# A change to a kernel

A Trainium2 kernel in raw Bass. Each change is traced through the code before it is run; then its result is given, and at the end why.

## The inputs

From the reference program:

~~~python
kernel_name = 'mk_gnn_resnorm_d4_gnn_r64_39b743'
~~~

The reference program's inputs, by name, type and shape:

~~~text
x: float32 [50000, 128]
src: int32 [25000]
dst: int32 [25000]
edge_weight: float32 [25000]
edge_weight1: float32 [25000, 1]
L0_gnn_W_edge: float32 [257, 128]
L0_gnn_b_edge: float32 [128]
L0_gnn_W_node: float32 [256, 128]
L0_gnn_b_node: float32 [128]
L1_gnn_q_w0: float32 [128, 128]
L1_gnn_q_b0: float32 [128]
L1_gnn_k_w0: float32 [128, 128]
L1_gnn_k_b0: float32 [128]
L1_gnn_v_w0: float32 [128, 128]
L1_gnn_v_b0: float32 [128]
L1_gnn_s_w0: float32 [128, 128]
L1_gnn_s_b0: float32 [128]
L1_gnn_q_w1: float32 [128, 128]
L1_gnn_q_b1: float32 [128]
L1_gnn_k_w1: float32 [128, 128]
L1_gnn_k_b1: float32 [128]
L1_gnn_v_w1: float32 [128, 128]
L1_gnn_v_b1: float32 [128]
L1_gnn_s_w1: float32 [128, 128]
L1_gnn_s_b1: float32 [128]
L2_gnn_W_l: float32 [128, 128]
L2_gnn_b_l: float32 [128]
L2_gnn_W_r: float32 [128, 128]
L2_gnn_b_r: float32 [128]
L2_gnn_W_e: float32 [1, 128]
L2_gnn_att: float32 [4, 32]
L2_gnn_bias: float32 [128]
L2_gnn_ln_w: float32 [128]
L2_gnn_ln_b: float32 [128]
L3_gnn_W: float32 [128, 128]
~~~

## The kernel

This version passes the check below. Parts that the changes do not touch are left out, as marked.

~~~python
from contextlib import ExitStack
import concourse.bass as bass
from concourse import mybir
from concourse.alu_op_type import AluOpType as ALU
F32 = mybir.dt.float32
BF16 = mybir.dt.bfloat16
I32 = mybir.dt.int32
U8 = mybir.dt.uint8
ACT = mybir.ActivationFunctionType
AX_X = mybir.AxisListType.X
P = 128
NODES, EDGES = 50000, 25000
TILE = 512
# ... lines 14 to 72 left out
def setup(nc, io, h):
    with ExitStack() as ctx:
        ctx.enter_context(nc.cleanup_on_exit())
        sem = lambda name: nc.alloc_semaphore("i_" + name)
        sb = lambda name, shape, dt=F32: ctx.enter_context(nc.sbuf_tensor("i_" + name, shape, dt))
        bank = lambda name: ctx.enter_context(nc.psum_tensor("i_" + name, [P, TILE], F32))
# ... lines 79 to 102 left out
        psw, psm, psr, psc, psy = (bank(n) for n in ("psw", "psm", "psr", "psc", "psy"))
        psb = [bank(f"psb{k}") for k in range(2)]
# ... lines 105 to 345 left out
def norm_sum(nc, dve, g, a, b, sq, var, sq_ready, var_ready, rstd_ready):
    dve.wait_ge(sq_ready, g.n + 1)
    wait(dve, rstd_ready, g.n - 1)
    nc.vector.tensor_reduce(var[:, g.slot, 4 * a:4 * b], by_row(sq[:, a:b, :].rearrange("p b n -> p (b n)")),
                            AX_X, ALU.add).then_inc(var_ready, 1)
def norm_scale(nc, act, h, g, a, b, var, lnv, rstd, var_ready, lnv_ready, rstd_ready, out_ready):
    act.wait_ge(var_ready, g.n + 1)
    wait(act, rstd_ready, g.n)
    nc.scalar.activation(lnv[:, 4 * a:4 * b], var[:, g.slot, 4 * a:4 * b], ACT.Ln, bias=h.eps[:, :],
# ... lines 355 to 357 left out
    nc.scalar.activation(rstd[:, g.slot, 4 * a:4 * b], lnv[:, 4 * a:4 * b], ACT.Exp,
# ... lines 359 to 391 left out
def layer0(nc, io, h):
    with ExitStack() as ctx:
        ctx.enter_context(nc.cleanup_on_exit())
        sem = lambda name: nc.alloc_semaphore("e_" + name)
        sb = lambda name, shape, dt=F32: ctx.enter_context(nc.sbuf_tensor(name, shape, dt))
# ... lines 397 to 404 left out
        cen, sq = sb("cen", [P, cen_slots, 3, TILE]), sb("sq", [P, 3, TILE])
        var, lnv, rstd = sb("var", [P, 2, 12]), sb("lnv", [P, 12]), sb("rstd", [P, 2, 12])
# ... lines 407 to 519 left out
        def _(act):
# ... lines 521 to 525 left out
            def step(t):
# ... lines 527 to 534 left out
                if g2:
# ... lines 536 to 540 left out
                    nc.scalar.activation(sq[:, a2:b2, :], cen[:, g2.at(cen_slots), a2:b2, :],
# ... lines 542 to 549 left out
                if g3:
                    norm_scale(nc, act, h, g3, a3, b3, var, lnv, rstd, var_ready, lnv_ready, rstd_ready, out_ready)
# ... lines 552 to 569 left out
        def _(dve):
            nc.vector.memset(erow[:, :, :], 0.0).then_inc(erow_zero, 1)
            def step(t):
# ... lines 573 to 600 left out
                if g2:
                    norm_sum(nc, dve, g2, a2, b2, sq, var, sq_ready, var_ready, rstd_ready)
                if g3:
# ... lines 604 to 609 left out
                    if b3 == 3:
                        nc.vector.tensor_tensor(rstd[:, g3.slot, 8:12], rstd[:, g3.slot, 8:12],
                                                h.ends[:, bass.ds(4 * e.n, 4)], ALU.mult).then_inc(masked, 1)
                        dve.wait_ge(masked, e.n + 1)
                    scale = rstd[:, g3.slot, 4 * a3:4 * b3].rearrange("p (b o) -> p b o", o=1).to_broadcast(
# ... lines 615 to 642 left out
def conv(nc, io, h, layer):
    with ExitStack() as ctx:
# ... lines 645 to 647 left out
        sb = lambda name, shape, dt=F32: ctx.enter_context(nc.sbuf_tensor(tag + name, shape, dt))
        bank = lambda name: ctx.enter_context(nc.psum_tensor(tag + name, [P, TILE], F32))
# ... lines 650 to 671 left out
        sq = sb("sq", [P, 3, TILE]) if layer else None
        var, lnv, rstd = sb("var", [P, 2, 12]), sb("lnv", [P, 12]), sb("rstd", [P, 2, 12])
        psT = [bank(f"psT{k}") for k in range(2)]
        psQ, psV, psA = bank("psQ"), bank("psV"), bank("psA")
        psE = [bank(f"psE{k}") for k in range(3)]
# ... lines 677 to 842 left out
        def _(act):
# ... lines 844 to 852 left out
            def scale_rows(t, g, a, b, first, end):
                act.wait_ge(rstd_ready, g.n + 1)
                free_of_stores(act, t, g, a, b, node_stored, edge_stored)
                for j in range(max(first, 4 * a), min(end, 4 * b)):
                    ins = nc.scalar.activation(quarters(xo[:, g.slot, j // 4, :])[j % 4],
                                               quarters(pre[:, g.slot, j // 4, :])[j % 4], ACT.Copy,
                                               scale=rstd[:, g.slot, j:j + 1])
                return ins
            def step(t):
# ... lines 862 to 876 left out
                if layer and g:
# ... lines 878 to 882 left out
                    nc.scalar.activation(sq[:, a:b, :], pre[:, g.slot, a:b, :], ACT.Square).then_inc(sq_ready, 1)
# ... lines 884 to 903 left out
                if layer and g:
                    norm_scale(nc, act, h, g, a, b, var, lnv, rstd, var_ready, lnv_ready, rstd_ready, out_ready)
# ... lines 906 to 922 left out
        def _(dve):
# ... lines 924 to 947 left out
            def step(t):
# ... lines 949 to 976 left out
                if layer and g:
                    norm_sum(nc, dve, g, a, b, sq, var, sq_ready, var_ready, rstd_ready)
# ... lines 979 to 1023 left out
def layer2(nc, io, h):
    with ExitStack() as ctx:
        ctx.enter_context(nc.cleanup_on_exit())
        sem = lambda name: nc.alloc_semaphore("g_" + name)
        sb = lambda name, shape, dt=F32: ctx.enter_context(nc.sbuf_tensor("g_" + name, shape, dt))
# ... lines 1029 to 1057 left out
        drop, expo, both = sb("drop", [P, chunk]), sb("expo", [P, 3, chunk]), sb("both", [P, chunk])
# ... lines 1059 to 1355 left out
        def _(dve):
# ... lines 1357 to 1365 left out
            def sums(var, sq, ready):
                nc.vector.tensor_reduce(var, by_row(sq.rearrange("p b n -> p (b n)")),
# ... lines 1368 to 1470 left out
                if is_tile(g1):
                    wait(dve, n1n_ready, g1)
                    wait(dve, sq1_ready, g1)
                    dve.wait_ge(en_ready, g1 + 1)
                    dve.wait_ge(node_landed[g1 % 4], 16 * (g1 // 4 + 1))
                    nc.vector.tensor_tensor(pre1[:, 0:2, :], psP[:, :, :], xn[:, g1 % 4, :, :],
                                            ALU.add).then_inc(pre1n_ready, 1)
                if is_tile(e1):
                    wait(dve, n1e_ready, e1)
                    wait(dve, sq1_ready, g1)
                    dve.wait_ge(ee_ready, e1 + 1)
                    dve.wait_ge(x2e_landed[e1 % 4], 16 * (e1 // 4 + 1))
                    nc.vector.tensor_tensor(pre1[:, 2, :], psU[:, 0, :], x2e[:, e1 % 4, :],
                                            ALU.add).then_inc(pre1e_ready, 1)
                if is_tile(e0):
                    v = values[:, e0 % ring, :, :]
                    dve.wait_ge(summed, e0 + 1)
                    wait(dve, ge_ready, e0 - 1)
                    nc.vector.tensor_tensor_scan(agg[:, e0 % 2, :], share[:, e0 % 2, 0, :], v[:, 0, :],
                                                 0.0 if e0 == 0 else agg[:, 1 - e0 % 2, TILE - 1:TILE],
                                                 ALU.mult, ALU.add).then_inc(agg_ready, 1)
                if now:
                    dve.wait_ge(v_kept, c + 1)
                    dve.wait_ge(ew_landed[c % 2], 16 * (c // 2 + 1))
                    wait(dve, z_added, c)
                    nc.vector.scalar_tensor_tensor(out=zw[:, :], in0=ew[:, c % 2, :], scalar=h.col("w_e"),
                                                   in1=values[:, c % ring, 0, :], op0=ALU.mult,
                                                   op1=ALU.add).then_inc(zw_ready, 1)
                if s1 is not None:
                    maximum_between_chunks(s1)
                if now:
                    dve.wait_ge(z_ready, c + 1)
                    dve.wait_ge(v_kept, c + 1)
                    wait(dve, zsl_ready, c)
                    nc.vector.scalar_tensor_tensor(out=low[:, :], in0=psZ[:, 0, :], scalar=h.b_self[:, :],
                                                   in1=values[:, c % ring, 1, :], op0=ALU.add,
                                                   op1=ALU.add).then_inc(low_ready, 1)
                    dve.wait_ge(z_ready, c + 1)
                    dve.wait_ge(zw_ready, c + 1)
                    wait(dve, zl_ready, c)
                    nc.vector.scalar_tensor_tensor(out=z[:, :], in0=psZ[:, 0, :], scalar=h.col("b_r"), in1=zw[:, :],
                                                   op0=ALU.add, op1=ALU.add).then_inc(z_added, 1)
                if s2 is not None:
                    sum_between_chunks(s2)
                if s1 is not None:
                    exponents(s1)
                if is_tile(g2):
                    wait(dve, node_stored[g2 % 2], 16 * (g2 // 2))
                    dve.wait_ge(fn_ready, g2 + 1)
                    nc.vector.tensor_tensor(pre2[:, g2 % 2, 0:2, :], psP[:, :, :], xn[:, g2 % 4, :, :],
                                            ALU.add).then_inc(pre2n_ready, 1)
                if is_group(g1):
                    dve.wait_ge(sq1_ready, g1 + 1)
                    wait(dve, lnv1_ready, g1)
                    sums(var1[:, 4 * a:4 * b], sq1[:, a:b, :], var1_ready)
                if now:
                    dve.wait_ge(low_ready, c + 1)
                    wait(dve, a_ready, c)
                    nc.vector.scalar_tensor_tensor(out=zsl[:, :], in0=low[:, :], scalar=0.2, in1=low[:, :],
                                                   op0=ALU.mult, op1=ALU.max).then_inc(zsl_ready, 1)
                    dve.wait_ge(z_added, c + 1)
                    wait(dve, a_ready, c)
                    nc.vector.scalar_tensor_tensor(out=zl[:, :], in0=z[:, :], scalar=0.2, in1=z[:, :],
                                                   op0=ALU.mult, op1=ALU.max).then_inc(zl_ready, 1)
                if s2 is not None:
                    weights(s2)
                if is_tile(e2):
                    wait(dve, edge_stored[e2 % 2], 16 * (e2 // 2))
                    dve.wait_ge(fe_ready, e2 + 1)
                    nc.vector.tensor_tensor(pre2[:, g2 % 2, 2, :], psU[:, 0, :], x2e[:, e2 % 4, :],
                                            ALU.add).then_inc(pre2e_ready, 1)
def layer3(nc, io, h):
    with ExitStack() as ctx:
        ctx.enter_context(nc.cleanup_on_exit())
        sem = lambda name: nc.alloc_semaphore("f_" + name)
        sb = lambda name, shape, dt=F32: ctx.enter_context(nc.sbuf_tensor("f_" + name, shape, dt))
        bank = lambda name: ctx.enter_context(nc.psum_tensor("f_" + name, [P, TILE], F32))
        table = io["x3"]
        in_slots, cont_slots, pair_slots = 8, 4, 4
        pairs = (STEPS + 1) // 2
# ... lines 1551 to 1561 stand in the diff
        pair_landed, pair_stored = [[sem(f"{n}{s}") for s in range(pair_slots)] for n in ("pair_landed", "pair_stored")]
        (scattered, sqn_ready, varn_ready, lnvn_ready, rstdn_ready, x4_ready, sqe_ready, vare_ready, lnve_ready,
         rstde_ready, xs_ready, xr_ready, turned, red_ready, y_ready, relu_ready, e_ready, pre_ready, sq_ready,
         var_ready, lnv_ready, rstd_ready, out_ready) = map(sem, (
             "scattered", "sqn_ready", "varn_ready", "lnvn_ready", "rstdn_ready", "x4_ready", "sqe_ready", "vare_ready",
             "lnve_ready", "rstde_ready", "xs_ready", "xr_ready", "turned", "red_ready", "y_ready", "relu_ready",
             "e_ready", "pre_ready", "sq_ready", "var_ready", "lnv_ready", "rstd_ready", "out_ready"))
        block = ctx.enter_context(nc.Block())
        ends = STEPS + 7
        is_pair = lambda k: 0 <= k < pairs
        per_row = lambda columns, n: columns.rearrange("p (b o) -> p b o", o=1).to_broadcast([P, n, P])
        def tiles_of(k):
            return 2 if 2 * k + 1 < STEPS else 1
        def flat(ap):
            return ap.rearrange("p t b n -> p (t b n)")
        def stores_of(s):
            return 16 * sum(tiles_of(k) for k in range(s, pairs, pair_slots))
        def loads_to(k):
            return 16 * sum(tiles_of(i) for i in range(k % pair_slots, k + 1, pair_slots))
        @block.gpsimd
        def _(pool):
            for n in range(STEPS):
                wait(pool, src_landed[n % in_slots], 64 * (n // in_slots))
                for j in range(4):
                    pool.indirect_dma_start(out=quarters(rows[:, n, :])[j], out_offset=None, in_=table,
                                            in_offset=edge_index(h.src_row, n, j)).then_inc(src_landed[n % in_slots], 16)
            for s in range(pair_slots):
                pool.wait_ge(pair_stored[s], stores_of(s))
            for n in range(STEPS):
                pool.wait_ge(out_ready, n + 1)
                for j in range(4):
                    pool.indirect_dma_start(out=io["out"], out_offset=edge_index(h.end_i, n, j),
                                            in_=quarters(rows[:, n, :])[j], in_offset=None,
                                            bounds_check=NODE_ROWS - 1, oob_is_err=False).then_inc(scattered, 16)
            pool.wait_ge(scattered, 64 * STEPS)
        @block.sync
        def _(sp):
            def load_pair(k):
                s = k % pair_slots
                wait(sp, pair_stored[s], 16 * 2 * (k // pair_slots))
                for t in range(tiles_of(k)):
                    sp.dma_start(xn[:, s, t, :, :], node_rows(table, 2 * k + t)).then_inc(pair_landed[s], 16)
            def load_edges(n):
                s = n % in_slots
                wait(sp, sq_ready, n - in_slots + 1)
                wait(sp, out_ready, n - in_slots + 1)
                sp.dma_start(by_row(x3r[:, s, :]), edge_rows(table, n)).then_inc(x3_landed[s], 16)
                wait(sp, red_ready, n - cont_slots + 1)
                sp.dma_start(cont[:, n % cont_slots, :], h.cont_flat[:, n * TILE:(n + 1) * TILE].to_broadcast([P, TILE])
                             ).then_inc(cont_landed[n % cont_slots], 16)
            load_pair(0)
            load_edges(0)
            for c in range(STEPS + 1):
                if is_pair(c + 1):
                    load_pair(c + 1)
                if c + 1 < STEPS:
                    load_edges(c + 1)
                if is_pair(c - 1):
                    s = (c - 1) % pair_slots
                    sp.wait_ge(x4_ready, c)
                    for t in range(tiles_of(c - 1)):
                        sp.dma_start(node_rows(io["out"], 2 * (c - 1) + t), xn[:, s, t, :, :]).then_inc(pair_stored[s], 16)
            for s in range(pair_slots):
                sp.wait_ge(pair_stored[s], stores_of(s))
        @block.tensor
        def _(pe):
            for c in range(ends):
                e1, e2, e3 = c - 1, c - 2, c - 3
                if is_tile(e1):
                    pe.wait_ge(xs_ready, e1 + 1)
                    wait(pe, red_ready, e1 - 1)
                    for o, x in zip(quarters(psT[e1 % 2]), quarters(rows[:, e1, :])):
                        ins = nc.tensor.transpose(o, x, h.w["ident"][:, :])
                    ins.then_inc(turned, 1)
                if is_tile(e2):
                    pe.wait_ge(red_ready, e2 + 1)
                    wait(pe, relu_ready, e2 - 1)
                    nc.tensor.matmul(psY[e2 % 2][:, :], h.w["w3t"][:, :], red[:, e2 % 2, :],
                                     start=True, stop=True).then_inc(y_ready, 1)
                if is_tile(e3):
# ... lines 1642 to 1647 left out
        def _(act):
            nc.scalar.preload_act_table_set(LN_EXP)
            for c in range(ends):
                e0, e1, e3, e5, e6 = c, c - 1, c - 3, c - 5, c - 6
                if is_tile(e0):
# ... lines 1653 to 1656 left out
                    nc.scalar.activation(sqe[:, 0, :], rows[:, e0, :], ACT.Square)
                    nc.scalar.activation(sqe[:, 1, :], x3r[:, s, :], ACT.Square).then_inc(sqe_ready, 1)
# ... lines 1659 to 1664 left out
                if is_tile(e1):
                    act.wait_ge(vare_ready, e1 + 1)
                    nc.scalar.activation(lnve[:, :], vare[:, :], ACT.Ln, bias=h.eps[:, :],
# ... lines 1668 to 1670 left out
                    nc.scalar.activation(rstde[:, :], lnve[:, :], ACT.Exp, scale=-0.5).then_inc(rstde_ready, 1)
                if is_pair(c - 1):
                    n = 8 * tiles_of(c - 1)
                    act.wait_ge(varn_ready, c)
                    nc.scalar.activation(lnvn[:, 0:n], varn[:, 0:n], ACT.Ln, bias=h.eps4[:, :],
# ... lines 1676 to 1678 left out
                    nc.scalar.activation(rstdn[:, 0:n], lnvn[:, 0:n], ACT.Exp, scale=-0.5).then_inc(rstdn_ready, 1)
# ... lines 1680 to 1683 left out
                if is_tile(e5):
                    act.wait_ge(pre_ready, e5 + 1)
                    wait(act, var_ready, e5)
                    nc.scalar.activation(sq[:, :], x3r[:, e5 % in_slots, :], ACT.Square).then_inc(sq_ready, 1)
                if is_tile(e6):
                    act.wait_ge(var_ready, e6 + 1)
                    nc.scalar.activation(lnv[:, :], var[:, :], ACT.Ln, bias=h.eps[:, :],
# ... lines 1691 to 1693 left out
                    nc.scalar.activation(rstd[:, :], lnv[:, :], ACT.Exp, scale=-0.5).then_inc(rstd_ready, 1)
        @block.vector
        def _(dve):
            for c in range(ends):
                e1, e2, e4, e6 = c - 1, c - 2, c - 4, c - 6
                if is_tile(e1):
                    dve.wait_ge(sqe_ready, e1 + 1)
                    wait(dve, lnve_ready, e1)
                    nc.vector.tensor_reduce(vare[:, :], by_row(sqe[:, :, :].rearrange("p t n -> p (t n)")),
                                            AX_X, ALU.add).then_inc(vare_ready, 1)
                if is_pair(c - 1):
# ... lines 1705 to 1707 left out
                    nc.vector.tensor_reduce(varn[:, 0:8 * n], by_row(flat(sqn[:, 0:n, :, :])), AX_X,
                                            ALU.add).then_inc(varn_ready, 1)
                if is_tile(e6):
                    dve.wait_ge(sq_ready, e6 + 1)
                    wait(dve, lnv_ready, e6)
                    nc.vector.tensor_reduce(var[:, :], by_row(sq[:, :]), AX_X, ALU.add).then_inc(var_ready, 1)
# ... lines 1714 to 1721 left out
                if is_tile(e1):
                    s = e1 % in_slots
                    dve.wait_ge(rstde_ready, e1 + 1)
                    nc.vector.tensor_tensor(by_row(rows[:, e1, :]), by_row(rows[:, e1, :]), per_row(rstde[:, 0:4], 4),
                                            ALU.mult).then_inc(xs_ready, 1)
                    nc.vector.scalar_tensor_tensor(out=by_row(x3r[:, s, :]), in0=by_row(x3r[:, s, :]), scalar=2.0,
                                                   in1=per_row(rstde[:, 4:8], 4), op0=ALU.mult,
                                                   op1=ALU.mult).then_inc(xr_ready, 1)
                if is_pair(c - 1):
                    s, n = (c - 1) % pair_slots, tiles_of(c - 1)
                    dve.wait_ge(rstdn_ready, c)
                    nc.vector.tensor_tensor(by_row(flat(xn[:, s, 0:n, :, :])), by_row(flat(xn[:, s, 0:n, :, :])),
                                            per_row(rstdn[:, 0:8 * n], 8 * n), ALU.mult).then_inc(x4_ready, 1)
# ... lines 1735 to 1739 left out
                if is_tile(e6):
                    dve.wait_ge(rstd_ready, e6 + 1)
                    wait(dve, turned, e6 + 1)
                    nc.vector.tensor_tensor(by_row(rows[:, e6, :]), by_row(x3r[:, e6 % in_slots, :]),
                                            per_row(rstd[:, :], 4), ALU.mult).then_inc(out_ready, 1)
def build(nc, io):
    with ExitStack() as ctx:
        sb = lambda name, shape, dt=F32: ctx.enter_context(nc.sbuf_tensor(name, shape, dt))
# ... lines 1748 to 1845 left out
~~~

## The check

Each version is built for the chip and then run in the instruction-level simulator with its race detector on. The run must end, and the outputs must be finite and agree with the reference within bounds. A version can fail by a data race, a semaphore race, a deadlock, NaN or inf, wrong values, a read of memory that it has not written, or a refusal by the build. The simulator fills memory that was never written with NaN and refuses most reads of bytes that still belong to an earlier tile. The race detector takes semaphore waits and drains, with what follows from them, as order. Queue order serves between TensorE's matmuls and transposes, except in the row-tile case below; on another engine it does not order a compute instruction's write after an earlier compute instruction's read, whatever the distance. It also counts as data races, when nothing orders them, two engines on one PSUM bank and 32-partition quadrant, reads included; two matmuls from different row tiles of one tiling mode into one bank and quadrant; and two Pool instructions in which different Q7 cores both read or both write the same 16 partitions, the cores being counted from each operand's start partition. A wait on an engine's compute instruction covers its earlier compute instructions. Most reads of SBUF or PSUM bytes last written under another tensor's name are refused, padding included.

## Change 1, to the kernel above

~~~diff
--- before.py
+++ after.py
@@ -1551,11 +1551,13 @@
         rows = sb("rows", [P, STEPS, TILE])
         x3r, cont = sb("x3r", [P, in_slots, TILE]), sb("cont", [P, cont_slots, TILE], U8)
         xn, sqn = sb("xn", [P, pair_slots, 2, 2, TILE]), sb("sqn", [P, 2, 2, TILE])
-        varn, lnvn, rstdn = (sb(n, [P, 16]) for n in ("varn", "lnvn", "rstdn"))
-        sqe, vare, lnve, rstde = sb("sqe", [P, 2, TILE]), sb("vare", [P, 8]), sb("lnve", [P, 8]), sb("rstde", [P, 8])
+        varn, lnvn = (sb(n, [P, 16]) for n in ("varn", "lnvn"))
+        sqe, vare, lnve = sb("sqe", [P, 2, TILE]), sb("vare", [P, 8]), sb("lnve", [P, 8])
         red, reluT = sb("red", [P, 2, TILE]), sb("reluT", [P, 2, TILE])
-        sq, var, lnv, rstd = sb("sq", [P, TILE]), sb("var", [P, 4]), sb("lnv", [P, 4]), sb("rstd", [P, 4])
+        sq, var, lnv = sb("sq", [P, TILE]), sb("var", [P, 4]), sb("lnv", [P, 4])
         psT, psY, psE = ([bank(f"{n}{k}") for k in range(2)] for n in ("psT", "psY", "psE"))
+        node_factors, edge_factors = bank("node_factors"), bank("edge_factors")
+        rstdn, rstde, rstd = node_factors[:, 0:16], edge_factors[:, 0:8], edge_factors[:, 8:12]
         x3_landed = [sem(f"x3_landed{s}") for s in range(in_slots)]
         src_landed = [sem(f"src_landed{s}") for s in range(in_slots)]
         cont_landed = [sem(f"cont_landed{s}") for s in range(cont_slots)]
~~~

### Trace

1. The diff has one hunk, in `layer3`.
- `rstdn` [P,16], `rstde` [P,8] and `rstd` [P,4] leave their SBUF allocations.
- Two new PSUM tensors are made by `bank`, each [128, 512] fp32: `node_factors` and `edge_factors`.
- `rstdn` becomes `node_factors[:, 0:16]`. `rstde` becomes `edge_factors[:, 0:8]` and `rstd` becomes `edge_factors[:, 8:12]`.
- No instruction, wait or semaphore changes.

2. PSUM space. `psT`, `psY` and `psE` take 2 banks each, so 6. The two new tensors hold 512 × 4 B = 2 KiB per partition each, which gives 8 banks of 8. It fits exactly.

3. Operand legality. ScalarE writes fp32 into PSUM through the three `ACT.Exp` lines, a 4-byte dtype, at byte offsets 0 and 32. The VectorE readers each take one PSUM tensor input: the other input is `rows`, `x3r` or `xn`, all in SBUF. GpSimd and the DMAs name none of the three factors. Each read follows a wait on its writer: `rstde_ready`, `rstdn_ready`, `rstd_ready`. Columns 0:8 and 8:12 are written under the name `f_edge_factors` before they are read.

4. The rule for shared banks. The Trainium skill, "PSUM — Partial Sum Buffer", states that two engines on one bank and quadrant collide even on disjoint columns. The check counts such a pair as a data race unless waits order it. All factors cover 128 partitions, so every quadrant is involved.

5. `node_factors`. ScalarE writes `rstdn[:, 0:n]` in trip c and raises `rstdn_ready` to c. VectorE reads after `dve.wait_ge(rstdn_ready, c)`. The next write, in trip c+1, follows `act.wait_ge(varn_ready, c+1)`. That value comes from the `varn` reduce of VectorE trip c+1, which stands after the `x4_ready` multiply of trip c. A wait on an engine's compute instruction covers its earlier compute instructions, so write and read alternate. For a last pair of one tile both sides use 0:8.

6. `edge_factors`, accesses per trip c.
- ScalarE: We(c) writes `rstde` for e1 = c−1, and later Wr(c) writes `rstd` for e6 = c−6.
- VectorE, in order: the `vare` reduce, the `varn` reduce, the `var` reduce for e6, lines 1714–1721, two reads Re(c) of `rstde[:, 0:4]` and `rstde[:, 4:8]`, the `xn` multiply, lines 1735–1739, and Rr(c) of `rstd`.

7. Trips 1 to 5. `is_tile(e6)` is false for e6 = −5 to −1, so only `rstde` is touched. Re(c) waits for `rstde_ready` ≥ c. We(c+1) follows `act.wait_ge(vare_ready, e1 + 1)` = c+1, raised by the first VectorE instruction of trip c+1, which comes after Re(c). These trips are ordered.

8. Is Rr(c) ordered with We? Rr(c) waits for `rstd_ready` ≥ c−5, raised by Wr(c), which follows We(c) on ScalarE and so covers it. We(c+1) needs `vare_ready` ≥ c+1, which covers Rr(c). Both directions close.

9. Is Wr(c) ordered with Re(c)? Take c = 6, with e1 = 5 and e6 = 0.
- Re(6) follows `dve.wait_ge(rstde_ready, 6)`. That covers We(6), which stands before Wr(6), so it does not place Wr(6) first.
- For the reverse order, ScalarE would need `xr_ready` ≥ 6, or a later VectorE count of trip 6.
- ScalarE's printed waits before Wr(6): `vare_ready` ≥ 6 and `varn_ready` ≥ 6 come from reduces ahead of Re(6).
- `act.wait_ge(var_ready, e6 + 1)` = 1 comes from the `var` reduce of trip 6, also ahead of Re(6).
- `act.wait_ge(pre_ready, e5 + 1)` = 2, with e5 = 1. The VectorE index list has e4 = c−4, so tile 1 under e4 falls in trip 5. The increment itself is not printed.
- None of the printed waits reaches Re(6). ScalarE can write columns 8:12 while VectorE reads columns 0:8 of the same bank.

10. Indirect chains. The e3 work on ScalarE for tile 3 rests on `y_ready` ≥ 4. That matmul waits for `red_ready` ≥ 4, and the transpose ahead of it on TensorE, for tile 4, waits for `xs_ready` ≥ 5, which is the first read of Re(5). The chain stops one trip short of Re(6).

11. Lines 1668–1670, 1676–1678, 1680–1683, 1691–1693 and 1714–1721 are left out and hold further waits; their contents are not assumed here.

12. Middle and last trips. At c = 20, Re waits for `rstde_ready` ≥ 20 and Wr for `var_ready` ≥ 15, with the same gap. It recurs through c = STEPS, the last trip where e1 is a tile. In trips STEPS+1 to STEPS+5 only `rstd` remains, ordered by `rstd_ready` and `var_ready`.

13. Weighing. Space, legality, first writes and `node_factors` close on printed lines. The pair Wr(c) and Re(c) shares one bank, involves two engines and has no ordering wait in the printed code from trip 6 onward. The missing order does not depend on timing. The build should accept the kernel, and the run is expected to stop with a PSUM bank conflict on `edge_factors` at trip 6 of `layer3`.

Verdict before the run: it fails with a data race (chance of passing: 10 in 100).

### Result

The version failed with a data race.

~~~text
PsumBankConflict: PSUM bank conflict (core 0): Activation WRITE(f_edge_factors) and the earlier DVE READ(f_edge_factors) both use PSUM bank 7, partitions 0-31, and nothing orders them: the earlier instruction is DVE instruction #2972 and engine Activation is only synchronized with DVE instructions through #2969.
Prior Instruction I-41558 : DVE TensorScalarPtr out=[dt.float32@f_x3r_set+2560:[[4096, 128], [1, 512]]] in=[dt.float32@f_x3r_set+2560:[[4096, 128], [1, 512]], 2, dt.float32@f_edge_factors_set+4:[[512, 128], [1, 4], [0, 128]]] op0=AluOpType.mult reverse0=False op1=AluOpType.mult reverse1=False apply_transpose=False is_tensor_scalar_addr=False is_scalar_tensor_tensor=True is_tensor_tensor_scan=False negate_second_output=False  update:S[f_xr_ready]++1
Current Instruction I-40374 : ACT Activation wait:S[f_lnv_ready]>=1 out=[dt.float32@f_edge_factors_set+8:[[512, 128], [1, 4]]] in=[dt.float32@f_lnv_set:[[4, 128], [1, 4]], 0, -0.5, 0] func=ActivationFunctionType.Exp  update:S[f_rstd_ready]++1
~~~

## Trying a fix

Step 9 found this fault. The Activation write is Wr(6), waiting on `f_lnv_ready` >= 1; DVE #2972, raising `f_xr_ready`, is the second read in Re(6), while synchronization reaches only #2969. No ninth bank exists for `rstd`; to keep it in PSUM, this fix gives Wr(c) a wait covering Re(c).

~~~diff
--- before.py
+++ after.py
@@ -1694,4 +1694,5 @@
                     act.wait_ge(lnv_ready, e6 + 1)
                     wait(act, out_ready, e6)
+                    act.wait_ge(xr_ready, min(c, STEPS))
                     nc.scalar.activation(rstd[:, :], lnv[:, :], ACT.Exp, scale=-0.5).then_inc(rstd_ready, 1)
         @block.vector
~~~

By trip c, `xr_ready` reaches min(c, STEPS), so the wait covers both `rstde` reads. The next `rstde` write remains behind Rr(c) through `vare_ready`. Re(c) needs We(c), not Wr(c), so the printed lines form no cycle. The remaining risk is a dependency in lines 1714-1721 on the delayed write, which looks unlikely because `rstd` serves the later e6 multiply. PSUM stays at eight banks. Chance of passing: 93 in 100.

The patched version passed the check.

The pass confirms that `act.wait_ge(xr_ready, min(c, STEPS))` closes the race without a deadlock; the patched version was not run on a chip. It cures the fault and keeps all three factors in PSUM. It gives up the overlap of the `rstd` Exp with the `rstde` reads. The forecast's "looks unlikely" about lines 1714-1721 was a guess at left-out lines; the run met no such deadlock.

## Why change 1 failed

The Trainium skill, "PSUM — Partial Sum Buffer", gives the deciding rule: two engines on one bank and quadrant collide even on disjoint columns. Before the change `rstde` and `rstd` were separate SBUF tensors and needed no mutual order. On a chip the harm comes when the accesses overlap in time: by that page the run ends with status 1004 and the read can return wrong data, while a write that collides only with a read was measured to land intact.

The trace in hindsight. Step 9 decided it and holds: it named the `rstd` write against the `rstde` reads from c = 6. Steps 9 (`pre_ready`) and 10 (`y_ready` ≥ 4 on ScalarE) rested partly on left-out lines. The message settles the doubt listed in step 11, since no hidden wait reaches the read. The patched version keeps `rstdn`, `rstde` and `rstd` in the two new banks, and its pass bears out steps 2, 5, 7 and 8 for the check. The trace named no second fault, and none showed.

To carry over. When tensors that different engines use move into one PSUM bank, pair every access by one engine with every access by another that touches the same 32-partition quadrant, reads against reads included, within a trip and across trips. Each pair needs an order in one direction, from waits and what follows from them; disjoint columns give no protection, while disjoint quadrants do.
